# A change to a kernel

A Trainium2 kernel in raw Bass. Each change is traced through the code before it is run; then its result is given, and at the end why.

## The inputs

From the reference program:

~~~python
kernel_name = 'mk_seq_postln_d1_jaxref_r4_68da40'
~~~

The reference program's inputs, by name, type and shape:

~~~text
L0_attn_x: float32 [8, 2048, 256]
L0_attn_q_w: float32 [256, 256]
L0_attn_q_b: float32 [256]
L0_attn_k_w: float32 [256, 256]
L0_attn_k_b: float32 [256]
L0_attn_v_w: float32 [256, 256]
L0_attn_v_b: float32 [256]
L0_attn_conv_w: float32 [256, 1, 3]
L0_attn_conv_b: float32 [256]
L0_attn_out_w: float32 [256, 256]
L0_attn_out_b: float32 [256]
L0_ffn_ln_gamma: float32 [256]
L0_ffn_ln_beta: float32 [256]
L0_ffn_fc1_q: int32 [256, 1024]
L0_ffn_fc1_scales: float32 [2, 1024]
L0_ffn_fc1_bias: float32 [1024]
L0_ffn_fc2_q: int32 [1024, 256]
L0_ffn_fc2_scales: float32 [8, 256]
L0_ffn_fc2_bias: float32 [256]
~~~

## The kernel

This version passes the check below. Parts that the changes do not touch are left out, as marked.

~~~python
from contextlib import ExitStack
import concourse.bass as bass
from concourse import mybir
F32 = mybir.dt.float32
F32R = mybir.dt.float32r
I32 = mybir.dt.int32
ALU = mybir.AluOpType
ACT = mybir.ActivationFunctionType
AX = mybir.AxisListType
P = 128
B, N, C = 8, 2048, 256
H, D = 16, 16
NK = N // 2
F = 1024
QB = 512
NB = B * N // QB
BPB = N // QB
CC = C // P
FC = F // P
TT = QB // P
KB = QB // 2
KT = NK // P
G = 4
HG = H // G
KROWS = 3 * D
HALF = P // 2
VC = 2 * D
DEN = NB * H // P
STEPS = G * KT
LEAD = 12
EPS = 1e-5
QB_C, KB_C, VB_C, CB_C, GA_C, BE_C, CW_C, B1_C = 0, 2, 4, 6, 8, 10, 12, 18
NCOLS = B1_C + FC
OB_R, B2_R, S1_R, S2_R = 0, C, 2 * C, 2 * C + CC * F
NROWS = S2_R + FC * C
def build_layer(nc, x, x_c, wq_t, wk_t, wv_t, wo_t, w1_q, w2_q, cols, rows, out):
# ... lines 37 to 47 left out
    with ExitStack() as whole:
        keep = lambda name, shape, dt=F32: whole.enter_context(nc.sbuf_tensor(name, shape, dt))
        col = keep("col", [P, NCOLS])
        ident = keep("ident", [P, P])
        wo = keep("wo", [P, CC, C])
        w1_hi, w1_lo = keep("w1_hi", [P, CC, F], F32R), keep("w1_lo", [P, CC, F], F32R)
        w2_hi, w2_lo = keep("w2_hi", [P, FC, C], F32R), keep("w2_lo", [P, FC, C], F32R)
        b1 = keep("b1", [P, FC])
        ob = keep("ob", [P, TT, C])
        b2_half = keep("b2_half", [P, TT, C])
        qb_scaled = keep("qb_scaled", [P, CC])
        minus_half = keep("minus_half", [P, TT])
        with ExitStack() as until_finish:
            room = lambda name, shape, dt=F32: until_finish.enter_context(nc.sbuf_tensor(name, shape, dt, side="right"))
            q_s = [room(f"q_s{g}", [P, 2, QB], F32R) for g in range(G)]
            k_s = [room(f"k_s{g}", [P, 2, NK], F32R) for g in range(G)]
# ... lines 64 to 72 stand in the diff
            x_res = [keep(f"x_res{i}", [P, TT, C]) for i in two]
            num, rden = ([keep(f"{name}{i}", [P, CC, QB]) for i in two] for name in ("num", "rden"))
            r1, x1, hid, x1_b2_0 = (keep(name, [P, TT, C]) for name in ("r1", "x1", "hid", "x1_b2_0"))
            h_hi, h_lo = keep("h_hi", [P, CC, QB], F32R), keep("h_lo", [P, CC, QB], F32R)
            shift, var_e, rstd = ([keep(f"{name}{i}", [P, TT]) for i in range(3)] for name in ("shift", "var_e", "rstd"))
            stats = [keep(f"stats{i}", [P, TT, 6]) for i in range(3)]
# ... lines 79 to 86 left out
def stage(nc):
    ctx = ExitStack()
    sb = lambda name, shape, dt=F32: ctx.enter_context(nc.sbuf_tensor(name, shape, dt))
    ps = lambda name, shape: ctx.enter_context(nc.psum_tensor(name, shape, F32))
    sem = lambda name: ctx.enter_context(nc.semaphore(name))
    return ctx, sb, ps, sem
# ... lines 93 to 98 left out
def load_kv(sp, e, b, g):
    for h in range(2):
        for r, src in enumerate((e["k_hi_d"], e["k_lo_d"], e["k_hi_d"])):
            heads = src[b][g * HG * D:(g + 1) * HG * D, :].rearrange("(a h d) t -> h d a t", h=2, d=D)
            at = h * HALF + r * D
            sp.dma_start(e["k_s"][g][at:at + D, :, :].bitcast(F32), heads[h]).then_inc(e["kv_loaded"][g], 16)
    vs = e["v_d"][b][:, g, :].rearrange("p (a d) -> p a d", d=D)
    sp.dma_start(e["v_s"][g][:, :, :, :].rearrange("p t h c -> p (t h) c")[:, :, 0:D], vs).then_inc(e["kv_loaded"][g], 16)
def load_rows(sp, e, n, j):
    sp.dma_start(e["x_res"][j][:, :, :], e["x_blk"][n]).then_inc(e["in_loaded"][j], 16)
    for c in range(CC):
        heads = slice(c * P // D, (c + 1) * P // D)
        sp.dma_start(e["num"][j][:, c, :], e["o_d"][n][heads, 0:D, :]).then_inc(e["in_loaded"][j], 16)
def load_rden(sp, e, n, j):
    for c in range(CC):
# ... lines 114 to 233 stand in the diff
        x_t = [sb(f"x_t{j}", [P, CC, QB]) for j in range(BPB)]
        conv = [sb(f"conv{i}", [P, CC, KB]) for i in two]
        acc = [sb(f"acc{i}", [P, CC, KB]) for i in two]
        q_f = [sb(f"q_f{i}", [P, CC, QB]) for i in two]
        q_hi = [sb(f"q_hi{i}", [P, CC, QB], F32R) for i in two]
        q_lo = [sb(f"q_lo{i}", [P, CC, QB], F32R) for i in two]
        k_f = [sb(f"k_f{i}", [P, CC, KB]) for i in two]
        k_hi = [sb(f"k_hi{i}", [P, CC, KB], F32R) for i in two]
        k_lo = [sb(f"k_lo{i}", [P, CC, KB], F32R) for i in two]
# ... lines 243 to 249 stand in the diff
        q_mm, k_mm, v_mm = sem("q_mm"), sem("k_mm"), sem("v_mm")
        q_up, k_up, v_up = sem("q_up"), sem("k_up"), sem("v_up")
        hi_up, lo_up, ones_up = sem("hi_up"), sem("lo_up"), sem("ones_up")
        begun = sem("sp_begun1")
        ST = 5 * 16
        CU = 2 * CC
        block = ctx.enter_context(nc.Block())
        def each_block(eng, body):
            with eng.Fori(0, B - 1) as b:
                for j in range(BPB):
                    body(b, j)
            for j in range(BPB):
                body(B - 1, j)
        @block.sync
        def _(sp):
            def load(b, j):
# ... lines 266 to 272 stand in the diff
                by_row = lambda a: a.rearrange("(c p) n -> p c n", p=P)
                sp.dma_start(by_row(q_hi_d[m]), q_hi[i][:, :, :].bitcast(F32)).then_inc(stored[i], 16)
                sp.dma_start(by_row(q_lo_d[m]), q_lo[i][:, :, :].bitcast(F32)).then_inc(stored[i], 16)
                keys = slice(j * KB, (j + 1) * KB)
                sp.dma_start(by_row(k_hi_d[b])[:, :, keys], k_hi[i][:, :, :].bitcast(F32)).then_inc(stored[i], 16)
                sp.dma_start(by_row(k_lo_d[b])[:, :, keys], k_lo[i][:, :, :].bitcast(F32)).then_inc(stored[i], 16)
                tiles = slice(j * KB // P * HG * D, (j + 1) * KB // P * HG * D)
                sp.dma_start(v_d[b][:, :, tiles], v_f[i][:, :, :, :].rearrange("p g t x -> p g (t x)")).then_inc(stored[i], 16)
            sp.sem_inc(begun, 1)
            for given in (conv_up, *stored):
                sp.sem_inc(given, 1)
# ... lines 284 to 293 stand in the diff
                    sp.wait_ge(q_mm, 1 + CC * m + 2 * CC)
                    sp.wait_ge(begun, 1)
                    sp.wait_ge(conv_up, 1 + CU * m + (2 * CU if j + 1 < BPB else CU))
                    sp.wait_ge(begun, 1)
                    load(b + 1, j)
                    store(b, j)
# ... lines 300 to 309 stand in the diff
        def _(pe):
            def products(b, j):
                m, i = BPB * b + j, j % 2
                pe.wait_ge(x_loaded[j], 16 * (b + 1))
                for h in range(CC):
                    pe.wait_ge(q_up, CC * m + h + 1)
                    for c in range(CC):
                        last = pe.matmul(q_ps[i][h][:, :], wq[:, c, h * P:(h + 1) * P], x_t[j][:, c, :],
                                         start=c == 0, stop=c == CC - 1)
                    last.then_inc(q_mm, 1)
                pe.wait_ge(conv_up, 1 + CU * m + CU)
                pe.wait_ge(k_up, 1 + CC * m)
                for h in range(CC):
                    for c in range(CC):
                        last = pe.matmul(k_ps[i][:, h, :], wk[:, c, h * P:(h + 1) * P], conv[i][:, c, :],
                                         start=c == 0, stop=c == CC - 1)
                last.then_inc(k_mm, 1)
# ... lines 327 to 341 stand in the diff
                                         bias=qb_scaled[:, h:h + 1], scale=float(D) ** -0.5).then_inc(q_up, 1)
                act.wait_ge(k_mm, m + 1)
                for h in range(CC):
                    nc.scalar.activation(k_f[i][:, h, :], k_ps[i][:, h, :], ACT.Identity,
                                         bias=col[:, KB_C + h:KB_C + h + 1]).then_inc(k_up, 1)
# ... lines 347 to 354 stand in the diff
            def convolve(b, j):
                m, i = BPB * b + j, j % 2
                dve.wait_ge(conv_up, 1 + CU * m)
                dve.wait_ge(v_mm, 1 + m)
                dve.wait_ge(x_loaded[j], 16 * (b + 1))
                w = lambda c, k: col[:, CW_C + 3 * c + k:CW_C + 3 * c + k + 1]
                for c in range(CC):
                    dve.tensor_scalar(acc[0][:, c, :], x_t[j][:, c, 0:QB:2], w(c, 1), col[:, CB_C + c:CB_C + c + 1],
                                      ALU.mult, ALU.add).then_inc(acc_up, 1)
                for c in range(CC):
                    dve.wait_ge(acc_up, 2 * CC * m + c + 1)
                    dve.scalar_tensor_tensor(out=acc[1][:, c, :], in0=x_t[j][:, c, 1:QB:2], scalar=w(c, 2),
                                             in1=acc[0][:, c, :], op0=ALU.mult, op1=ALU.add).then_inc(acc_up, 1)
                for c in range(CC):
                    dve.wait_ge(acc_up, 2 * CC * m + CC + c + 1)
                    dve.scalar_tensor_tensor(out=conv[i][:, c, 1:KB], in0=x_t[j][:, c, 1:QB - 1:2], scalar=w(c, 0),
                                             in1=acc[1][:, c, 1:KB], op0=ALU.mult, op1=ALU.add).then_inc(conv_up, 1)
                    if j == 0:
                        dve.tensor_copy(conv[i][:, c, 0:1], acc[1][:, c, 0:1]).then_inc(conv_up, 1)
# ... lines 374 to 377 left out
            def upper_halves(b, j):
                m, i = BPB * b + j, j % 2
                dve.wait_ge(stored[i], 1 + BPB * ST // 2 * b + ST * (j // 2))
                dve.wait_ge(q_up, CC * m + 3 * CC)
                dve.tensor_copy(q_hi[i][:, :, :], q_f[i][:, :, :]).then_inc(hi_up, 1)
                dve.wait_ge(k_up, 1 + CC * m + 2 * CC)
# ... lines 384 to 389 stand in the diff
                    convolve(b + (j + 1) // BPB, (j + 1) % BPB)
                    upper_halves(b, j)
            for j in range(BPB):
# ... lines 393 to 400 stand in the diff
                    pool.wait_ge(stored[i], 1 + BPB * ST // 2 * b + ST * (j // 2))
                    pool.wait_ge(hi_up, 2 * m + 1)
                    pool.tensor_tensor(q_lo[i][:, :, :], q_f[i][:, :, :], q_hi[i][:, :, :].bitcast(F32),
                                       ALU.subtract).then_inc(lo_up, 1)
                    pool.wait_ge(hi_up, 2 * m + 2)
                    pool.tensor_tensor(k_lo[i][:, :, :], k_f[i][:, :, :], k_hi[i][:, :, :].bitcast(F32),
                                       ALU.subtract).then_inc(lo_up, 1)
def attention(nc, e):
    o_d, all_dens, all_rdens, ident, q_s, k_s, v_s, q_loaded, kv_loaded = (
        e[k] for k in ("o_d", "all_dens", "all_rdens", "ident", "q_s", "k_s", "v_s", "q_loaded", "kv_loaded"))
    x_res, num, rden, r1, x1, hid, h_hi, h_lo, shift, stats, mv, var_e, rstd, wo, ob, b2_half, minus_half = (
        e[k] for k in ("x_res", "num", "rden", "r1", "x1", "hid", "h_hi", "h_lo", "shift", "stats", "mv", "var_e", "rstd",
                       "wo", "ob", "b2_half", "minus_half"))
# ... lines 414 to 419 stand in the diff
        RING = 3
        probs = [sb(f"probs{i}", [P, HG, QB]) for i in two]
        half_max = [sb(f"half_max{i}", [P, 2, 2 * TT, 2]) for i in two]
        neg_max = [sb(f"neg_max{i}", [P, TT * HG]) for i in two]
        max_row = [sb(f"max_row{i}", [TT * HG, P], F32R) for i in two]
        o_sb = [sb(f"o_sb{i}", [P, QB]) for i in two]
        dens = [sb(f"dens{k}", [P, QB]) for k in range(DEN - 1)]
        score_ps = [ps(f"score_ps{i}", [P, QB]) for i in range(RING)]
        first_ps = [ps(f"first_ps{i}", [P, 2, NK // 2]) for i in two]
        pv_ps = ps("pv_ps", [P, QB])
        m_loaded = [sem(f"m_loaded{g}") for g in groups]
        o_stored = [sem(f"o_stored{i}") for i in two]
        first_mm, first_used, maxed, turned, row_up = (
            sem(n) for n in ("first_mm", "first_used", "maxed", "max_turned", "row_up"))
# ... lines 434 to 439 stand in the diff
        ROWS_AT = STEPS - 5
        FIRSTS = 2 * STEPS * NB
        TURN = (2 * KT - LEAD) % KT
        AFTER = TURN + 2
        def bank(s, u):
            return score_ps[(4 * s + u + (s - AFTER + KT) // KT) % RING]
        assert (4 * STEPS + G) % RING == 0
        block = ctx.enter_context(nc.Block())
        @block.sync
        def _(sp):
            def load_max(n, g):
                sp.wait_ge(row_up, 1 + G * n + g + 1)
                sp.wait_ge(begun, 1)
                for h in half_rows:
                    at = h * HALF + KROWS
                    row = q_s[g][at:at + 1, :, :].rearrange("p a (t q) -> p (a t) q", t=TT)
                    sp.dma_start(row.bitcast(F32), max_row[g % 2][h * 2 * TT:(h + 1) * 2 * TT, :].bitcast(F32))\
                        .then_inc(m_loaded[g], 16)
            def one_block(n, refill, next_kv):
                for g in groups:
# ... lines 460 to 479 left out
                    sp.wait_ge(o_up, 1 + G * n + g + 1)
# ... lines 481 to 483 left out
            sp.sem_inc(begun, 1)
            for given in (*o_stored, *m_loaded, o_up, row_up, ht_mm, hlo_up, r1_up, x1b_up, hid_up):
                sp.sem_inc(given, 1)
            for g in groups[1:]:
                load_kv(sp, e, 0, g)
# ... lines 489 to 494 stand in the diff
            for j in range(BPB - 1):
                one_block(BPB * (B - 1) + j, True, None)
            for i in two:
                sp.wait_ge(o_stored[i], 1 + OS * (DEN - 1) * P // H * G // 2)
            for k in range(DEN - 1):
# ... lines 500 to 510 left out
        def _(pe):
            def first(n, part, u):
# ... lines 513 to 523 left out
                done = pe.matmul(first_ps[keys][:, h, :], q_s[g][at, a, t * P:(t + 1) * P],
# ... lines 525 to 546 left out
            def weigh(n, s):
                g, t = s // KT, s % KT
                if t == 0:
                    pe.wait_ge(o_up, 1 + G * n + g)
                pe.wait_ge(exped, 4 * (STEPS * n + s + 1) + RING)
                for h in range(HG):
                    last = pe.matmul(pv_ps[h * VC:(h + 1) * VC, :], v_s[g][:, t, h, :], probs[s % 2][:, h, :],
                                     start=t == 0, stop=t == KT - 1)
                last.then_inc(pv_done, 1)
            def first_rows(t):
                if t == 0:
                    pe.wait_ge(attn_up, 1)
                    pe.wait_ge(first_used, FIRSTS + 1)
                for c in range(CC):
                    last = pe.matmul(first_ps[0][:, t // 2, t % 2 * C:(t % 2 + 1) * C], num[0][:, c, t * P:(t + 1) * P],
# ... lines 562 to 567 stand in the diff
                for c in range(CC):
                    for t in range(TT):
                        last = pe.transpose(first_ps[1][:, c, t * P:(t + 1) * P], hid[:, t, c * P:(c + 1) * P], ident[:, :])
                    last.then_inc(ht_mm, 1)
            def one_block(n, more):
                for s in range(STEPS):
# ... lines 574 to 581 left out
                    if follow:
                        score(n, s + 1, 2, more)
                    if ahead:
                        first(n, s + LEAD, 2)
                        first(n, s + LEAD, 3)
                    if follow:
                        score(n, s + 1, 3, more)
# ... lines 589 to 594 stand in the diff
            pe.sem_inc(exped, RING)
            for part in range(LEAD):
                for u in range(4):
                    first(0, part, u)
                if part - LEAD == TURN - KT:
                    turn_max(0, part - LEAD)
# ... lines 601 to 607 left out
        def _(act):
            def exps(n, s):
                n, s = (n + 1, 0) if s == STEPS else (n, s)
                k = STEPS * n + s
                act.wait_ge(pv_done, k + 1)
                for u in range(HG):
                    act.wait_ge(scored, 4 * k + u + 1)
                    nc.scalar.activation(probs[s % 2][:, u, :], bank(s, u)[:, :], ACT.Exp).then_inc(exped, 1)
            def one_block(n, more):
                for s in range(STEPS):
                    if more or s + 1 < STEPS:
                        exps(n, s + 1)
                    if s % KT == KT - 1:
                        g = s // KT
                        act.wait_ge(o_stored[g % 2], 1 + OS * 2 * n + OS * (g // 2))
                        act.wait_ge(pv_done, STEPS * n + s + 1 + 2)
                        nc.scalar.activation(o_sb[g % 2][:, :], pv_ps[:, :], ACT.Copy).then_inc(o_up, 1)
            act.sem_inc(pv_done, 2)
            exps(0, 0)
            with act.Fori(0, NB - 1) as n:
                one_block(n, True)
            one_block(NB - 1, False)
            act.wait_ge(shifted[1], 1)
            for t in range(TT):
                nc.scalar.activation(hid[:, t, :], x1[:, t, :], ACT.Identity, bias=shift[1][:, t:t + 1],
                                     scale=rstd[1][:, t:t + 1]).then_inc(hid_up, 1)
            for c in range(CC):
                act.wait_ge(ht_mm, 1 + c + 1)
                nc.scalar.activation(h_hi[:, c, :], first_ps[1][:, c, :], ACT.Copy).then_inc(hhi_up, 1)
        @block.vector
        def _(dve):
# ... lines 639 to 650 left out
            def rows(n, s):
                g = (s - TURN) // KT + 1
                n, g = (n + 1, 0) if g == G else (n, g)
                slot, full = (g - 2, n + 1) if g >= 2 else (g + 2, n)
# ... lines 655 to 657 left out
            def first_statistics(k, src):
# ... lines 659 to 664 left out
                dve.tensor_scalar(var_e[k][:, :], mv[k][:, :, 1], EPS, None, ALU.add).then_inc(st[k], 1)
# ... lines 666 to 671 left out
            for part in range(LEAD):
                maxima(0, part)
                if part - LEAD == TURN - KT:
                    rows(0, part - LEAD)
            with dve.Fori(0, NB - 1) as n:
                one_block(n, True)
            one_block(NB - 1, False)
# ... lines 679 to 684 stand in the diff
                dve.tensor_tensor(r1[:, 2 * a:2 * a + 2, :], first_ps[0][:, a, :].rearrange("p (t c) -> p t c", c=C),
                                  x_res[0][:, 2 * a:2 * a + 2, :], ALU.add).then_inc(r1_up, 1)
            dve.wait_ge(r1_up, 1 + 2)
            first_statistics(0, r1)
            dve.wait_ge(pw[0], 1)
            for t in range(TT):
                dve.tensor_scalar(x1[:, t, :], r1[:, t, :], mv[0][:, t, 0:1], rstd[0][:, t:t + 1],
                                  ALU.subtract, ALU.mult).then_inc(x1_up, 1)
# ... lines 693 to 695 left out
            dve.scalar_tensor_tensor(out=shift[1][:, :], in0=mv[1][:, :, 0], scalar=-1.0, in1=rstd[1][:, :],
                                     op0=ALU.mult, op1=ALU.mult).then_inc(shifted[1], 1)
            for c in range(CC):
                dve.wait_ge(hhi_up, c + 1)
                dve.tensor_tensor(h_lo[:, c, :], first_ps[1][:, c, :], h_hi[:, c, :].bitcast(F32), ALU.subtract)\
# ... lines 701 to 706 stand in the diff
                pool.tensor_tensor(x_res[j][:, :, :], x_res[j][:, :, :], ob[:, :, :], ALU.add).then_inc(xob_up, 1)
            for k in two:
                pool.wait_ge(st[k], 2 * TT + 1)
                pool.tensor_tensor(rstd[k][:, :], var_e[k][:, :], minus_half[:, :], ALU.pow).then_inc(pw[k], 1)
            pool.wait_ge(x1_up, TT)
            pool.tensor_tensor(e["x1_b2_0"][:, :, :], x1[:, :, :], b2_half[:, :, :], ALU.add).then_inc(x1b_up, 1)
def finish(nc, e):
    x_blk, out_blk, o_d, rden_d, all_dens, all_rdens, ident, wo = (
        e[k] for k in ("x_blk", "out_blk", "o_d", "rden_d", "all_dens", "all_rdens", "ident", "wo"))
    w1_hi, w1_lo, w2_hi, w2_lo, b1, ob, b2_half, minus_half = (
# ... lines 717 to 722 left out
    ctx, sb, ps, sem = stage(nc)
    with ctx:
        two = range(2)
# ... lines 726 to 748 left out
        block = ctx.enter_context(nc.Block())
# ... lines 750 to 768 left out
        def _(sp):
            def body(r):
                n = r.n
                if r.has(0) and r.has(2):
                    sp.wait_ge(r1_up, 2 * n + 3)
                    sp.wait_ge(sp_begun, 1)
                    load_rows(sp, e, n + 2, r.buf(2))
                    load_rden(sp, e, n + 2, r.buf(2))
                if r.has(-2):
                    sp.wait_ge(y_up, 1 + TT * n - TT)
                    sp.wait_ge(sp_begun, 1)
                    sp.dma_start(out_blk[n - 2], y_out[r.buf(-2)][:, :, :]).then_inc(out_stored[r.buf(-2)], 16)
            sp.sem_inc(sp_begun, 1)
            for given in out_stored:
                sp.sem_inc(given, 1)
            sp.dma_start(dens[:, :], all_dens[DEN - 1]).then_inc(den_loaded, 16)
            def last_rden():
                sp.wait_ge(rden_up, 1)
                sp.dma_start(all_rdens[DEN - 1], dens[:, :]).then_inc(rden_stored, 16)
                sp.wait_ge(rden_stored, 16)
            rounds(sp, body, last_rden)
            for j in two:
                sp.wait_ge(out_stored[j], 1 + 16 * NB // 2)
        @block.tensor
        def _(pe):
            def project_out(n, j):
                pe.wait_ge(attn_up, n + 1)
                pe.wait_ge(r1_up, 1 + 2 * n)
                for t in range(TT):
                    for c in range(CC):
                        last = pe.matmul(proj_ps[t // 2][:, t % 2, :], num[j][:, c, t * P:(t + 1) * P], wo[:, c, :],
# ... lines 800 to 802 left out
            def turn_hidden(n):
                pe.wait_ge(hid_up, 1 + TT * n + TT)
                pe.wait_ge(hlo_up, 1 + CC * n)
                for c in range(CC):
                    for t in range(TT):
                        last = pe.transpose(ht_ps[c][:, t * P:(t + 1) * P], hid[:, t, c * P:(c + 1) * P], ident[:, :])
                    last.then_inc(ht_mm, 1)
            def fc1(n, f):
# ... lines 811 to 815 left out
                for i, (w, h, c) in enumerate(pairs):
                    last = pe.matmul(fc1_ps[f % 2][:, :], w[:, c, cut], h[:, c, :], start=i == 0,
                                     stop=i == len(pairs) - 1)
                last.then_inc(fc1_mm, 1)
            def fc2(n, j, part):
# ... lines 821 to 823 left out
                t, half = part // 2, part % 2
                cut = slice(t * P, (t + 1) * P)
                for f in range(half * FC // 2, (half + 1) * FC // 2):
                    for i, (a, w) in enumerate(((a_hi, w2_hi), (a_hi, w2_lo), (a_lo, w2_hi))):
                        last = pe.matmul(fc2_ps[t // 2][:, t % 2, :], a[j][:, f, cut], w[:, f, :],
# ... lines 829 to 847 left out
        def _(act):
            def hidden_hi(n):
                act.wait_ge(fc1_mm, 1 + FC * n)
                for c in range(CC):
                    act.wait_ge(ht_mm, 1 + CC * n + c + 1)
                    nc.scalar.activation(h_hi[:, c, :], ht_ps[c][:, :], ACT.Copy).then_inc(hhi_up, 1)
            def silu(n, f):
                act.wait_ge(alo_up, FC * n + f + 1)
                act.wait_ge(fc1_mm, 1 + FC * n + f + 1)
                nc.scalar.activation(act_f[f % RING][:, :], fc1_ps[f % 2][:, :], ACT.Silu,
                                     bias=b1[:, f:f + 1]).then_inc(act_up, 1)
            def normalise(n, k, src, dst, up):
                act.wait_ge(shifted[k], n + 1)
                for t in range(TT):
                    nc.scalar.activation(dst[:, t, :], src[:, t, :], ACT.Identity, bias=shift[k][:, t:t + 1],
                                         scale=rstd[k][:, t:t + 1]).then_inc(up, 1)
            def body(r):
                n = r.n
                for f in range(FC):
                    if r.has(0):
                        silu(n, f)
                    if f == 2 and r.has(-2):
                        act.wait_ge(out_stored[r.buf(-2)], 1 + 16 * r.pair(-2))
                        normalise(n - 2, 2, r3, y_out[r.buf(-2)], y_up)
                    if f == 4 and r.has(1):
                        act.wait_ge(ht_mm, 1 + CC * n + CC)
                        normalise(n + 1, 1, x1, hid, hid_up)
                if r.has(1):
                    hidden_hi(n + 1)
            act.sem_inc(act_up, 2)
            act.sem_inc(y_up, 1)
            rounds(act, body)
# ... lines 880 to 961 left out
        def _(pool):
            def root(n, k):
                pool.wait_ge(st[k], SN * (n + 1))
                pool.tensor_tensor(rstd[k][:, :], var_e[k][:, :], minus_half[:, :], ALU.pow).then_inc(pw[k], 1)
            def lower(n, j, f):
                pool.wait_ge(ahi_up, FC * n + f + 1)
                pool.tensor_tensor(a_lo[j][:, f, :], act_f[f % RING][:, :], a_hi[j][:, f, :].bitcast(F32), ALU.subtract)\
                    .then_inc(alo_up, 1)
            def body(r):
                n = r.n
                tile = (lambda f: lower(n, r.buf(0), f)) if r.has(0) else (lambda f: None)
                tile(0)
                if r.has(-2):
                    root(n - 2, 2)
                if r.has(1):
                    root(n + 1, 0)
                tile(1)
                tile(2)
                if r.has(1):
                    root(n + 1, 1)
                tile(3)
                if r.has(2):
                    j = r.buf(2)
                    pool.wait_ge(in_loaded[j], LD * (r.pair(2) + 1))
                    pool.tensor_tensor(num[j][:, :, :], num[j][:, :, :], rden[j][:, :, :], ALU.mult).then_inc(attn_up, 1)
                tile(4)
                if r.has(2):
                    pool.tensor_tensor(x_in[j][:, :, :], x_in[j][:, :, :], ob[:, :, :], ALU.add).then_inc(xob_up, 1)
                tile(5)
                if r.has(1):
                    pool.wait_ge(x1_up, TT * n + 2 * TT)
                    pool.tensor_tensor(x1_b2[r.buf(1, UNROLL)][:, :, :], x1[:, :, :], b2_half[:, :, :], ALU.add)\
                        .then_inc(x1b_up, 1)
                tile(6)
                tile(7)
            rounds(pool, body)
# ... lines 998 to 1006 left out
    cols = np.concatenate([by_channel(v) for v in (L0_attn_q_b, L0_attn_k_b, L0_attn_v_b, L0_attn_conv_b,
                                                   L0_ffn_ln_gamma, L0_ffn_ln_beta)]
                          + [conv_w, by_channel(L0_ffn_fc1_bias)], axis=1)
    rows = np.concatenate([np.asarray(v).reshape(1, -1) for v in (L0_attn_out_b, L0_ffn_fc2_bias, L0_ffn_fc1_scales,
                                                                  L0_ffn_fc2_scales)], axis=1)
# ... lines 1012 to 1027 left out
~~~

## The check

Each version is built for the chip and then run in the instruction-level simulator with its race detector on. The run must end, and the outputs must be finite and agree with the reference within bounds. A version can fail by a data race, a semaphore race, a deadlock, NaN or inf, wrong values, a read of memory that it has not written, or a refusal by the build. The simulator fills memory that was never written with NaN and refuses most reads of bytes that still belong to an earlier tile. The race detector takes semaphore waits and drains, with what follows from them, as order. Queue order serves between TensorE's matmuls and transposes, except in the row-tile case below; on another engine it does not order a compute instruction's write after an earlier compute instruction's read, whatever the distance. It also counts as data races, when nothing orders them, two engines on one PSUM bank and 32-partition quadrant, reads included; two matmuls from different row tiles of one tiling mode into one bank and quadrant; and two Pool instructions in which different Q7 cores both read or both write the same 16 partitions, the cores being counted from each operand's start partition. A wait on an engine's compute instruction covers its earlier compute instructions. Most reads of SBUF or PSUM bytes last written under another tensor's name are refused, padding included.

## Change 1, to the kernel above

~~~diff
--- before.py
+++ after.py
@@ -64,9 +64,11 @@
             v_s = [room(f"v_s{g}", [P, KT, HG, VC]) for g in range(G)]
             q_loaded = [until_finish.enter_context(nc.semaphore(f"q_loaded{g}")) for g in range(G)]
             kv_loaded = [until_finish.enter_context(nc.semaphore(f"kv_loaded{g}")) for g in range(G)]
+            w_int, w_s = room("w_int", [P, CC, F], I32), room("w_s", [P, CC, F])
+            w1_f = room("w1_f", [P, CC, F])
+            w_loaded = until_finish.enter_context(nc.semaphore("w_loaded"))
             with ExitStack() as until_attention:
                 wq, wk, wv = (until_attention.enter_context(nc.sbuf_tensor(n, [P, CC, C], F32, side="right")) for n in ("wq", "wk", "wv"))
-                setup(nc, locals())
                 project(nc, locals())
             two = range(2)
             mark = lambda name: whole.enter_context(nc.semaphore(name))
@@ -114,120 +116,21 @@
         heads = slice(c * P // D, (c + 1) * P // D)
         each_row = e["rden_d"][n][heads, :].unsqueeze(1).to_broadcast([P // D, D, QB])
         sp.dma_start(e["rden"][j][:, c, :], each_row).then_inc(e["in_loaded"][j], 16)
-def setup(nc, e):
-    col, ident, wo, b1, ob, b2_half = (e[k] for k in ("col", "ident", "wo", "b1", "ob", "b2_half"))
-    qb_scaled, minus_half = e["qb_scaled"], e["minus_half"]
-    ctx, sb, ps, sem = stage(nc)
-    with ctx:
-        row = sb("row", [1, S1_R])
-        w1_int, w2_int = sb("w1_int", [P, CC, F], I32), sb("w2_int", [P, FC, C], I32)
-        w1_s, w2_s = sb("w1_s", [P, CC, F]), sb("w2_s", [P, FC, C])
-        w1_f, w2_f = sb("w1_f", [P, CC, F]), sb("w2_f", [P, FC, C])
-        w1_g = sb("w1_g", [P, CC, F])
-        ones, half = sb("ones", [P, P]), sb("half", [1, P])
-        vb_wide = sb("vb_wide", [P, CC, P])
-        ob_ps, b2_ps, b1_ps = ps("ob_ps", [P, C]), ps("b2_ps", [P, C]), ps("b1_ps", [P, FC])
-        small_loaded, w1_loaded, w2_loaded, wo_loaded, wqkv_loaded = (
-            sem(n) for n in ("small_loaded", "w1_loaded", "w2_loaded", "wo_loaded", "wqkv_loaded"))
-        consts, masked, vb_up, bias_up = (sem(n) for n in ("consts", "masked", "vb_up", "bias_up"))
-        w1_up, w2_up, scaled, full_up, hi_up, b1_done = (
-            sem(n) for n in ("w1_up", "w2_up", "w2_scaled", "full_up", "w_hi_up", "b1_done"))
-        FH = FC // 2
-        pieces = ([(w1_g[:, c, :], e["w1_hi"][:, c, :], e["w1_lo"][:, c, :]) for c in range(CC)]
-                  + [tuple(w[:, k:k + FH, :] for w in (w2_f, e["w2_hi"], e["w2_lo"])) for k in (0, FH)])
-        block = ctx.enter_context(nc.Block())
-        @block.sync
-        def _(sp):
-            by_row = lambda a: a.rearrange("(a p) n -> p a n", p=P)
-            sp.dma_start(col[:, :], e["cols"]).then_inc(small_loaded, 16)
-            sp.dma_start(w1_int[:, :, :], by_row(e["w1_q"])).then_inc(w1_loaded, 16)
-            for c in range(CC):
-                scales = e["rows"][:, S1_R + c * F:S1_R + (c + 1) * F]
-                sp.dma_start(w1_s[:, c, :], scales.to_broadcast([P, F])).then_inc(w1_loaded, 16)
-            sp.dma_start(row[:, :], e["rows"][:, 0:S1_R]).then_inc(small_loaded, 16)
-            sp.dma_start(w2_int[:, :, :], by_row(e["w2_q"])).then_inc(w2_loaded, 16)
-            for k in (0, FH):
-                scales = e["rows"][:, S2_R + k * C:S2_R + (k + FH) * C]
-                sp.dma_start(w2_s[:, k:k + FH, :].rearrange("p a n -> p (a n)"), scales.to_broadcast([P, FH * C]))\
-                    .then_inc(w2_loaded, 16)
-            sp.dma_start(wo[:, :, :], by_row(e["wo_t"])).then_inc(wo_loaded, 16)
-            for name in ("wq", "wk", "wv"):
-                sp.dma_start(e[name][:, :, :], by_row(e[name + "_t"])).then_inc(wqkv_loaded, 16)
-            sp.wait_ge(wqkv_loaded, 3 * 16)
-        @block.gpsimd
-        def _(pool):
-            pool.memset(ones[:, :], 1.0).then_inc(consts, 1)
-            pool.memset(half[:, :], 0.5).then_inc(consts, 1)
-            pool.memset(minus_half[:, :], -0.5).then_inc(consts, 1)
-            pool.memset(ident[:, :], 0.0).then_inc(masked, 1)
-            pool.wait_ge(masked, 1)
-            pool.affine_select(out=ident[:, :], in_=ident[:, :], compare_op=ALU.not_equal, fill=1.0, base=0,
-                               pattern=[[-1, P]], channel_multiplier=1).then_inc(masked, 1)
-            pool.wait_ge(masked, 2)
-            for g in range(G):
-                for h in range(2):
-                    pool.memset(e["k_s"][g][h * HALF + 2 * D:(h + 1) * HALF, :, :].bitcast(F32), 1.0)\
-                        .then_inc(masked, 1)
-            pool.wait_ge(masked, 2 + 2 * G)
-            for i, (full, hi, lo) in enumerate(pieces):
-                pool.wait_ge(hi_up, i + 1)
-                pool.tensor_tensor(lo, full, hi.bitcast(F32), ALU.subtract)
-        @block.scalar
-        def _(act):
-            act.wait_ge(w2_loaded, 3 * 16)
-            for k in (0, FH):
-                nc.scalar.activation(w2_s[:, k:k + FH, :], w2_s[:, k:k + FH, :], ACT.Copy, scale=0.5)\
-                    .then_inc(scaled, 1)
-        @block.tensor
-        def _(pe):
-            pe.wait_ge(consts, 3)
-            pe.wait_ge(small_loaded, 2 * 16)
-            pe.matmul(b2_ps[:, :], half[:, :], row[:, B2_R:B2_R + C], start=True, stop=True).then_inc(bias_up, 1)
-            pe.wait_ge(w1_up, CC)
-            for f in range(FC):
-                for c in range(CC):
-                    last = pe.matmul(b1_ps[:, f:f + 1], w1_f[:, c, f * P:(f + 1) * P], col[:, BE_C + c:BE_C + c + 1],
-                                     start=c == 0, stop=c == CC - 1)
-            last.then_inc(b1_done, 1)
-            pe.wait_ge(vb_up, CC)
-            pe.wait_ge(wo_loaded, 16)
-            for c in range(CC):
-                pe.matmul(ob_ps[:, :], vb_wide[:, c, :], wo[:, c, :], start=c == 0, stop=False)
-            pe.matmul(ob_ps[:, :], ones[0:1, :], row[:, OB_R:OB_R + C], start=False, stop=True).then_inc(bias_up, 1)
-        @block.vector
-        def _(dve):
-            dve.wait_ge(consts, 3)
-            dve.wait_ge(small_loaded, 2 * 16)
-            for c in range(CC):
-                dve.tensor_scalar(vb_wide[:, c, :], ones[:, :], col[:, VB_C + c:VB_C + c + 1], None,
-                                  ALU.mult).then_inc(vb_up, 1)
-            dve.tensor_scalar(qb_scaled[:, :], col[:, QB_C:QB_C + CC], float(D) ** -0.5, None, ALU.mult)
-            dve.wait_ge(w1_loaded, (1 + CC) * 16)
-            for c in range(CC):
-                dve.scalar_tensor_tensor(out=w1_f[:, c, :], in0=w1_int[:, c, :], scalar=-128.0, in1=w1_s[:, c, :],
-                                         op0=ALU.add, op1=ALU.mult).then_inc(w1_up, 1)
-            for c in range(CC):
-                dve.wait_ge(w1_up, c + 1)
-                dve.tensor_scalar(w1_g[:, c, :], w1_f[:, c, :], col[:, GA_C + c:GA_C + c + 1], None,
-                                  ALU.mult).then_inc(full_up, 1)
-            for c in range(CC):
-                dve.wait_ge(full_up, c + 1)
-                dve.tensor_copy(pieces[c][1], pieces[c][0]).then_inc(hi_up, 1)
-            for i, k in enumerate((0, FH)):
-                dve.wait_ge(scaled, i + 1)
-                dve.scalar_tensor_tensor(out=w2_f[:, k:k + FH, :], in0=w2_int[:, k:k + FH, :], scalar=-128.0,
-                                         in1=w2_s[:, k:k + FH, :], op0=ALU.add, op1=ALU.mult).then_inc(full_up, 1)
-            for i in range(CC, CC + 2):
-                dve.wait_ge(full_up, i + 1)
-                dve.tensor_copy(pieces[i][1], pieces[i][0]).then_inc(hi_up, 1)
-            dve.wait_ge(bias_up, 2)
-            dve.tensor_copy(b2_half[:, :, :], b2_ps[:, :].unsqueeze(1).to_broadcast([P, TT, C]))
-            dve.tensor_copy(ob[:, :, :], ob_ps[:, :].unsqueeze(1).to_broadcast([P, TT, C]))
-            dve.wait_ge(b1_done, 1)
-            dve.tensor_tensor(b1[:, :], b1_ps[:, :], col[:, B1_C:B1_C + FC], ALU.add)
+def load_w1(sp, e):
+    sp.dma_start(e["w_int"][:, :, :], e["w1_q"].rearrange("(a p) n -> p a n", p=P)).then_inc(e["w_loaded"], 16)
+    for c in range(CC):
+        scales = e["rows"][:, S1_R + c * F:S1_R + (c + 1) * F]
+        sp.dma_start(e["w_s"][:, c, :], scales.to_broadcast([P, F])).then_inc(e["w_loaded"], 16)
+def load_w2(sp, e):
+    sp.dma_start(e["w_int"][:, :, :].rearrange("p c n -> p (c n)").rearrange("p (a n) -> p a n", n=C),
+                 e["w2_q"].rearrange("(a p) n -> p a n", p=P)).then_inc(e["w_loaded"], 16)
+    for c in range(CC):
+        scales = e["rows"][:, S2_R + c * F:S2_R + (c + 1) * F]
+        sp.dma_start(e["w_s"][:, c, :], scales.to_broadcast([P, F])).then_inc(e["w_loaded"], 16)
 def project(nc, e):
     x_cols, col, wq, wk, wv, qb_scaled, v_s = (e[k] for k in ("x_cols", "col", "wq", "wk", "wv", "qb_scaled", "v_s"))
     q_hi_d, q_lo_d, k_hi_d, k_lo_d, v_d = (e[k] for k in ("q_hi_d", "q_lo_d", "k_hi_d", "k_lo_d", "v_d"))
+    ident, wo, ob, b2_half, minus_half, k_s = (e[k] for k in ("ident", "wo", "ob", "b2_half", "minus_half", "k_s"))
     ctx, sb, ps, sem = stage(nc)
     with ctx:
         two = range(2)
@@ -243,7 +146,13 @@
         v_f = [sb(f"v_f{i}", [P, G, KB // P, HG * D]) for i in two]
         q_ps = [[ps(f"q_ps{i}_{c}", [P, QB]) for c in range(CC)] for i in two]
         k_ps = [ps(f"k_ps{i}", [P, CC, KB]) for i in two]
-        v_ps = [ps(f"v_ps{i}", [P, KB // P, C]) for i in two]
+        v_ps = ps("v_ps", [P, KB // P, C])
+        bias_ps = ps("bias_ps", [P, 2, C])
+        row = sb("row", [1, S1_R])
+        ones, half = sb("ones", [P, P]), sb("half", [1, P])
+        vb_wide = sb("vb_wide", [P, CC, P])
+        col_loaded, wqkv_loaded, ob_loaded = (sem(n) for n in ("col_loaded", "wqkv_loaded", "ob_loaded"))
+        consts, masked, qb_up, vb_up, bias_up = (sem(n) for n in ("consts", "masked", "qb_up", "vb_up", "bias_up"))
         x_loaded = [sem(f"x_loaded{j}") for j in range(BPB)]
         stored = [sem(f"stored{i}") for i in two]
         acc_up, conv_up = sem("acc_up"), sem("conv_up")
@@ -266,7 +175,7 @@
                 sp.dma_start(x_t[j][:, :, :], x_cols[b][:, :, j * QB:(j + 1) * QB]).then_inc(x_loaded[j], 16)
             def store(b, j):
                 m, i = BPB * b + j, j % 2
-                done = 2 * m + 7
+                done = 2 * m + 5
                 sp.wait_ge(lo_up, done)
                 sp.wait_ge(v_up, done)
                 sp.wait_ge(begun, 1)
@@ -284,10 +193,17 @@
             sp.sem_inc(k_up, 1 + CC)
             sp.sem_inc(v_mm, 2)
             sp.sem_inc(q_mm, 1 + CC)
-            sp.sem_inc(lo_up, 5)
-            sp.sem_inc(v_up, 5)
-            for j in range(BPB):
+            sp.sem_inc(lo_up, 3)
+            sp.sem_inc(v_up, 3)
+            by_row = lambda a: a.rearrange("(a p) n -> p a n", p=P)
+            load(0, 0)
+            sp.dma_start(col[:, :], e["cols"]).then_inc(col_loaded, 16)
+            for name in ("wq", "wk", "wv"):
+                sp.dma_start(e[name][:, :, :], by_row(e[name + "_t"])).then_inc(wqkv_loaded, 16)
+            for j in range(1, BPB):
                 load(0, j)
+            sp.dma_start(row[:, :], e["rows"][:, 0:S1_R]).then_inc(ob_loaded, 16)
+            sp.dma_start(wo[:, :, :], by_row(e["wo_t"])).then_inc(ob_loaded, 16)
             with sp.Fori(0, B - 1) as b:
                 for j in range(BPB):
                     m = BPB * b + j
@@ -300,10 +216,13 @@
             for i in two:
                 sp.wait_ge(stored[i], 1 + ST * BPB // 2)
             sp.wait_ge(ones_up, G)
+            sp.wait_ge(masked, 2 + 2 * G)
             load_kv(sp, e, 0, 0)
             load_q(sp, e, 0, 0)
             for j in range(BPB):
                 store(B - 1, j)
+                if j == 0:
+                    load_w1(sp, e)
             for i in two:
                 sp.wait_ge(stored[i], 1 + ST * NB // 2)
         @block.tensor
@@ -327,15 +246,23 @@
                 pe.wait_ge(v_up, 3 + 2 * m)
                 for t in range(KB // P):
                     for c in range(CC):
-                        last = pe.matmul(v_ps[i][:, t, :], conv[i][:, c, t * P:(t + 1) * P], wv[:, c, :],
+                        last = pe.matmul(v_ps[:, t, :], conv[i][:, c, t * P:(t + 1) * P], wv[:, c, :],
                                          start=c == 0, stop=c == CC - 1)
                 last.then_inc(v_mm, 1)
+            pe.wait_ge(wqkv_loaded, 3 * 16)
             each_block(pe, products)
+            pe.wait_ge(consts, 3)
+            pe.wait_ge(ob_loaded, 2 * 16)
+            pe.matmul(bias_ps[:, 1, :], half[:, :], row[:, B2_R:B2_R + C], start=True, stop=True).then_inc(bias_up, 1)
+            pe.wait_ge(vb_up, CC)
+            for c in range(CC):
+                pe.matmul(bias_ps[:, 0, :], vb_wide[:, c, :], wo[:, c, :], start=c == 0, stop=False)
+            pe.matmul(bias_ps[:, 0, :], ones[0:1, :], row[:, OB_R:OB_R + C], start=False, stop=True).then_inc(bias_up, 1)
         @block.scalar
         def _(act):
             def products_out(b, j):
                 m, i = BPB * b + j, j % 2
-                act.wait_ge(lo_up, 3 + 2 * m)
+                act.wait_ge(lo_up, 1 + 2 * m)
                 for h in range(CC):
                     act.wait_ge(q_mm, 1 + CC * m + h + 1 + CC)
                     nc.scalar.activation(q_f[i][:, h, :], q_ps[i][h][:, :], ACT.Identity,
@@ -347,8 +274,9 @@
                 act.wait_ge(stored[i], 1 + BPB * ST // 2 * b + ST * (j // 2))
                 act.wait_ge(v_mm, 1 + m + 2)
                 nc.scalar.activation(v_f[i][:, :, :, :].rearrange("p g t x -> p t g x"),
-                                     v_ps[i][:, :, :].rearrange("p t (g x) -> p t g x", g=G), ACT.Copy).then_inc(v_up, 2)
+                                     v_ps[:, :, :].rearrange("p t (g x) -> p t g x", g=G), ACT.Copy).then_inc(v_up, 2)
             act.sem_inc(q_up, 2 * CC)
+            act.wait_ge(qb_up, 1)
             each_block(act, products_out)
         @block.vector
         def _(dve):
@@ -384,6 +312,12 @@
                 dve.tensor_copy(k_hi[i][:, :, :], k_f[i][:, :, :]).then_inc(hi_up, 1)
             for g in range(G):
                 dve.memset(v_s[g][:, :, :, :], 1.0).then_inc(ones_up, 1)
+            dve.wait_ge(col_loaded, 16)
+            dve.tensor_scalar(qb_scaled[:, :], col[:, QB_C:QB_C + CC], float(D) ** -0.5, None, ALU.mult).then_inc(qb_up, 1)
+            dve.wait_ge(consts, 3)
+            for c in range(CC):
+                dve.tensor_scalar(vb_wide[:, c, :], ones[:, :], col[:, VB_C + c:VB_C + c + 1], None,
+                                  ALU.mult).then_inc(vb_up, 1)
             convolve(0, 0)
             with dve.Fori(0, B - 1) as b:
                 for j in range(BPB):
@@ -393,8 +327,23 @@
                 if j + 1 < BPB:
                     convolve(B - 1, j + 1)
                 upper_halves(B - 1, j)
+            dve.wait_ge(bias_up, 2)
+            dve.tensor_copy(b2_half[:, :, :], bias_ps[:, 1, :].unsqueeze(1).to_broadcast([P, TT, C]))
+            dve.tensor_copy(ob[:, :, :], bias_ps[:, 0, :].unsqueeze(1).to_broadcast([P, TT, C]))
         @block.gpsimd
         def _(pool):
+            pool.memset(ones[:, :], 1.0).then_inc(consts, 1)
+            pool.memset(half[:, :], 0.5).then_inc(consts, 1)
+            pool.memset(minus_half[:, :], -0.5).then_inc(consts, 1)
+            pool.memset(ident[:, :], 0.0).then_inc(masked, 1)
+            pool.wait_ge(masked, 1)
+            pool.affine_select(out=ident[:, :], in_=ident[:, :], compare_op=ALU.not_equal, fill=1.0, base=0,
+                               pattern=[[-1, P]], channel_multiplier=1).then_inc(masked, 1)
+            pool.wait_ge(masked, 2)
+            for g in range(G):
+                for h in range(2):
+                    pool.memset(k_s[g][h * HALF + 2 * D:(h + 1) * HALF, :, :].bitcast(F32), 1.0).then_inc(masked, 1)
+            pool.wait_ge(masked, 2 + 2 * G)
             with pool.Fori(0, B) as b:
                 for j in range(BPB):
                     m, i = BPB * b + j, j % 2
@@ -414,6 +363,8 @@
     in_loaded, st, pw, shifted, attn_up, xob_up, proj_mm, r1_up, x1_up, x1b_up, hid_up, ht_mm, hhi_up, hlo_up = (
         e[k] for k in ("in_loaded", "st", "pw", "shifted", "attn_up", "xob_up", "proj_mm", "r1_up", "x1_up", "x1b_up",
                        "hid_up", "ht_mm", "hhi_up", "hlo_up"))
+    col, b1, w_int, w_s, w1_f, w_loaded = (e[k] for k in ("col", "b1", "w_int", "w_s", "w1_f", "w_loaded"))
+    w1_hi, w1_lo, w2_hi, w2_lo = (e[k] for k in ("w1_hi", "w1_lo", "w2_hi", "w2_lo"))
     ctx, sb, ps, sem = stage(nc)
     with ctx:
         two, groups = range(2), range(G)
@@ -434,6 +385,7 @@
         scored, exped, pv_done, o_up = (sem(n) for n in ("scored", "exped", "pv_done", "o_up"))
         den_loaded, rden_up, rden_stored = sem("early_den_loaded"), sem("early_rden_up"), sem("early_rden_stored")
         begun = sem("sp_begun2")
+        w_up, w_used, b1_mm = sem("w_up"), sem("w_used"), sem("b1_mm")
         QL, KVL, ML, OS = 6 * 16, 7 * 16, 2 * 16, 16
         half_rows = range(2)
         LD = (1 + 2 * CC) * 16
@@ -489,6 +441,8 @@
                 load_q(sp, e, 0, g)
                 if g == 1:
                     load_max(0, 0)
+            sp.wait_ge(w_used, 1)
+            load_w2(sp, e)
             with sp.Fori(0, B - 1) as b:
                 for j in range(BPB):
                     one_block(BPB * b + j, True, b + 1 if j == BPB - 1 else None)
@@ -562,6 +516,14 @@
                                      wo[:, c, :], start=c == 0, stop=c == CC - 1)
                 if t % 2:
                     last.then_inc(proj_mm, 1)
+            def hidden_bias():
+                pe.wait_ge(w_used, 1)
+                pe.wait_ge(first_used, FIRSTS + 2)
+                for f in range(FC):
+                    for c in range(CC):
+                        last = pe.matmul(first_ps[1][:, 0, f:f + 1], w1_f[:, c, f * P:(f + 1) * P],
+                                         col[:, BE_C + c:BE_C + c + 1], start=c == 0, stop=c == CC - 1)
+                last.then_inc(b1_mm, 1)
             def first_hidden():
                 pe.wait_ge(first_used, FIRSTS + 2)
                 pe.wait_ge(hid_up, 1 + TT)
@@ -589,6 +551,8 @@
                     weigh(n, s)
                     if s % KT == TURN and (more or s + KT < STEPS):
                         turn_max(n, s)
+                    if not more and s == STEPS - LEAD + 1:
+                        hidden_bias()
                     if not more and ROWS_AT <= s < ROWS_AT + TT:
                         first_rows(s - ROWS_AT)
             pe.sem_inc(first_used, 2)
@@ -679,6 +643,8 @@
             dve.wait_ge(den_loaded, 16 * (DEN - 1))
             for k in range(DEN - 1):
                 dve.reciprocal(dens[k][:, :], dens[k][:, :]).then_inc(rden_up, 1)
+            dve.wait_ge(b1_mm, 1)
+            dve.tensor_tensor(b1[:, :], first_ps[1][:, 0, 0:FC], col[:, B1_C:B1_C + FC], ALU.add)
             dve.wait_ge(xob_up, 1)
             for a in two:
                 dve.wait_ge(proj_mm, a + 1)
@@ -701,6 +667,41 @@
                     .then_inc(hlo_up, 1)
         @block.gpsimd
         def _(pool):
+            pool.wait_ge(w_loaded, 3 * 16)
+            for c in range(CC):
+                pool.tensor_scalar(w1_f[:, c, :], w_int[:, c, :], -128.0, 1.0, ALU.add, ALU.mult).then_inc(w_up, 1)
+            for c in range(CC):
+                pool.wait_ge(w_up, c + 1)
+                pool.tensor_tensor(w1_f[:, c, :], w1_f[:, c, :], w_s[:, c, :], ALU.mult).then_inc(w_up, 1)
+            for c in range(CC):
+                pool.wait_ge(w_up, CC + c + 1)
+                pool.tensor_tensor(w_s[:, c, :], w1_f[:, c, :], col[:, GA_C + c:GA_C + c + 1].to_broadcast([P, F]),
+                                   ALU.mult).then_inc(w_up, 1)
+            for c in range(CC):
+                pool.wait_ge(w_up, 2 * CC + c + 1)
+                pool.tensor_copy(w1_hi[:, c, :], w_s[:, c, :]).then_inc(w_up, 1)
+            for c in range(CC):
+                pool.wait_ge(w_up, 3 * CC + c + 1)
+                pool.tensor_tensor(w1_lo[:, c, :], w_s[:, c, :], w1_hi[:, c, :].bitcast(F32), ALU.subtract).then_inc(w_up, 1)
+            pool.wait_ge(w_up, 5 * CC)
+            pool.sem_inc(w_used, 1)
+            FH = FC // CC
+            pool.wait_ge(w_loaded, 2 * 3 * 16)
+            for c in range(CC):
+                pool.tensor_scalar(w_int[:, c, :].bitcast(F32), w_int[:, c, :], -128.0, 0.5, ALU.add, ALU.mult)\
+                    .then_inc(w_up, 1)
+            for c in range(CC):
+                pool.wait_ge(w_up, 5 * CC + c + 1)
+                pool.tensor_tensor(w_s[:, c, :], w_int[:, c, :].bitcast(F32), w_s[:, c, :], ALU.mult).then_inc(w_up, 1)
+            for c in range(CC):
+                pool.wait_ge(w_up, 6 * CC + c + 1)
+                pool.tensor_copy(w2_hi[:, c * FH:(c + 1) * FH, :].rearrange("p a n -> p (a n)"), w_s[:, c, :])\
+                    .then_inc(w_up, 1)
+            for c in range(CC):
+                pool.wait_ge(w_up, 7 * CC + c + 1)
+                half = slice(c * FH, (c + 1) * FH)
+                pool.tensor_tensor(w2_lo[:, half, :].rearrange("p a n -> p (a n)"), w_s[:, c, :],
+                                   w2_hi[:, half, :].rearrange("p a n -> p (a n)").bitcast(F32), ALU.subtract).then_inc(w_up, 1)
             for j in two:
                 pool.wait_ge(in_loaded[j], LD)
                 pool.tensor_tensor(num[j][:, :, :], num[j][:, :, :], rden[j][:, :, :], ALU.mult).then_inc(attn_up, 1)
~~~

### Trace

1. Hunks in order.
- `build_layer` gains right-side `w_int`, `w_s`, `w1_f` and semaphore `w_loaded`; the `setup` call goes.
- `setup` becomes `load_w1`/`load_w2`.
- `project` unpacks constants; `v_ps` goes from two banks to one; `bias_ps`, `row`, `ones`, `half`, `vb_wide` and new semaphores arrive.
- SP: `done` becomes 2m+5, the `lo_up`/`v_up` seeds become 3, loads are reordered, a `masked` wait and `load_w1` are added.
- PE: `wqkv_loaded` wait, bias matmuls. ACT: `lo_up` at 1+2m, `qb_up` wait. DVE: `qb_scaled`, `vb_wide`, bias copies. Pool: the constants.
- `attention`: `w_up`, `w_used`, `b1_mm`; SP runs `load_w2`; PE runs `hidden_bias`; DVE writes `b1`; Pool dequantises.

2. SBUF, project stage, bytes per partition. Left: 104+512+2048+16384+16384+32+4096+4096+8+16 = 43680. Right: q_s 16384, k_s 32768, v_s 16384, new 24576, wq/wk/wv 6144 = 96256. Stage: x_t 16384, conv and acc 8192, q_* 24576, k_* 12288, v_f 4096, row 2048, ones and half 1024, vb_wide 1024 = 69632. Sum 209568, against about 208 KiB.

3. SBUF, attention. Left keeps 43680, plus x_res 8192, num/rden 16384, r1/x1/hid/x1_b2_0 16384, h_hi/h_lo 8192, statistics about 528 = 49680. Right, without wq/wk/wv, 90112. Stage: probs 16384, half_max 256, neg_max 128, max_row 1024, o_sb 4096, dens 3×2048 = 28032. Sum 211504, leaving about 1,300. Rounding the 16-byte tiles to 32 costs about 200. Lines 79 to 86 are left out; `mv` is counted at 96. The printed tensors fit, narrowly.

4. PSUM in project: q_ps 4, k_ps 2, v_ps 1, bias_ps 1 (2×256×4 = 2048 bytes), total 8 banks. Exactly full.

5. Does single `v_ps` get overwritten early? After k copies `v_up` = 3+2k. PE waits `3 + 2 * m`: m=0 needs 3 (the seed), m=1 needs 5 (copy 0), m=31 needs 65 (31 copies). So ACT has read every earlier block. ACT's copy m waits `v_mm` at m+3 with seed 2, hence product m. No cycle between these two waits: copy m−1 needs product m−1, not product m. The wait that had allowed two buffers now allows one.

6. `lo_up` = 3 + 2 per block. The store waits 2m+5, so block m is complete: 5 at m=0, 67 at m=31. ACT waits 1+2m, giving m−1 blocks finished, which protects `q_f[i]` of block m−2. At m=0 Pool cannot add before ACT passes, as its work follows `hi_up`, itself after `q_up`; only the SP seed meets that wait.

7. Waits removed with `setup`, and their replacements. `col`: DVE waits `col_loaded` before `qb_scaled` and `convolve`, and ACT follows through `qb_up`. wq/wk/wv: PE waits 48. `wo` and `row`: PE waits `ob_loaded` 32. `ones`/`half`: PE and DVE wait `consts` 3. The k_s fill covers rows 32–63 of each half, while `load_kv` writes rows 0–47, an overlap at 32–47; `sp.wait_ge(masked, 2 + 2 * G)` precedes the first `load_kv`, so the fill comes first.

8. `bias_ps` holds two groups in one bank. Does the second start damage the first? The b2 group is finished in one matmul; the later `start=True` clears bits, not data, per the Trainium skill's PSUM page, so column block 1 survives. The ob group then accumulates in its own columns. DVE reads after `bias_up` 2, and nothing on PE follows. The K=1 and K=128 operands all start at partition 0, so no second row tile appears.

9. `load_w1` writes w_int/w_s, which nothing else uses in project; Pool waits `w_loaded` 48. SP issues `load_w2` after `w_used`, which Pool raises after `w_up` 10, so both readers of w_int and w_s have finished; Pool's wait at 48 has been passed too, so the second three increments cannot meet it. The next wait is 96. SP's stall depends only on DMAs already issued: no deadlock.

10. Pool chain, CC=2: `w_up` 1–2 convert, 3–4 multiply by scale, 5–6 gamma into w_s, 7–8 hi, 9–10 lo; each stage waits its predecessor's count, so in-place rewrites and the overwrite of the scales are ordered. Second half 11–18. Writing `w_int[...].bitcast(F32)` over its own int32 is elementwise at equal size, under the same name. Layout: FH = 4, 4×256 = 1024 = F, and the scale slices agree. Factor 0.5 sits in the second operation, replacing ACT's scaling. Pool operands are all in SBUF and start at partition 0. Legal.

11. Could `hidden_bias` hit first_ps[1] in use? STEPS = 32, so it runs in the last block at s=21. `first(n, s+LEAD)` would issue its last part, 31, at s=19; the exact guard is left out. The wait at FIRSTS+2 (seed 2, then two per part) means all maxima were read. Might DVE need a later PE step? The last `turn_max` is at s=20 (20+8 < 32; s=28 is excluded), already issued. DVE can finish.

12. Within `hidden_bias`, each column has start then accumulate before the next column's start; a later clear leaves finished data. It reads `w1_f`, finished at `w_up` 4 and not written again, after `w_used`.

13. DVE reads first_ps[1] after `b1_mm`, placed after the reciprocals, so the rden chain that `first_rows` needs is not delayed. `first_hidden` rewrites this bank after `hid_up`, which follows `shifted[1]`, a later DVE instruction; a wait on it covers the `b1` read. `first_rows` and the r1 reads use first_ps[0], other banks.

14. `b1`, w2_lo and ob have no closing increment of their own; they are consumed in the next stage, past a block's end. The removed `setup` likewise left its last writes to that boundary, but the boundary's code is not printed.

15. Weighing: counts, orders and values are consistent. The riskiest new access is the matmul into `first_ps[1]`, closed by `pe.wait_ge(first_used, FIRSTS + 2)` and, on the far side, by the `shifted[1]`–`hid_up` chain. The tight attention space is the residual doubt. The forecast is that the version will pass.

Verdict before the run: it passes the check (chance of passing: 79 in 100).

### Result

The version passed the check. It also gave the right result on a Trainium2 chip.

## Why change 1 passed

A near version failed with a data race:

~~~text
RaceCondition: Serialization hazard (Pool instruction with Q7 core 2 writing SBUF partitions 32-47 then Pool instruction with Q7 core 0 writing SBUF partitions 32-47): the earlier instruction is Pool instruction #10 and engine Pool is only synchronized with Pool instructions through #8 when the current instruction issues; two Q7 cores both reading, or both writing, the same 16 SBUF partitions at the same time can corrupt data and hang the Pool engine (seen on trn2 hardware). Make the Pool engine wait for the earlier instruction's completion before it issues the current one.
Earlier instruction:
[cut]
~~~

From that version to this one:

~~~diff
--- before.py
+++ after.py
@@ -340,7 +340,9 @@
             pool.affine_select(out=ident[:, :], in_=ident[:, :], compare_op=ALU.not_equal, fill=1.0, base=0,
                                pattern=[[-1, P]], channel_multiplier=1).then_inc(masked, 1)
+            pool.wait_ge(masked, 2)
             for g in range(G):
                 for h in range(2):
                     pool.memset(k_s[g][h * HALF + 2 * D:(h + 1) * HALF, :, :].bitcast(F32), 1.0).then_inc(masked, 1)
+            pool.wait_ge(masked, 2 + 2 * G)
             with pool.Fori(0, B) as b:
                 for j in range(BPB):
~~~

The moved Pool constants change start partition in mid-stream. `pool.affine_select` writes `ident` from partition 0, so its Q7 core 2 writes partitions 32-47. `k_s[g][h * HALF + 2 * D:(h + 1) * HALF, :, :]` starts at 32 or 96, and at 32 core 0 writes 32-47. The tensors differ, but two cores write the same 16 partitions.

The rule comes from the message and the check: two Pool instructions in which different cores write the same 16 partitions need a wait on completion or an explicit drain between them. The Trainium skill adds that consecutive Pool instructions are not a barrier between the cores.

`pool.wait_ge(masked, 2)` supplies that order here: the `ident` memset and the `affine_select` give one increment each. The near version lacked it. Its message gives cores 2 and 0 on 32-47 and Pool synchronized through #8 only; the pair is likely the `affine_select` and the first `k_s` memset.

`pool.wait_ge(masked, 2 + 2 * G)`, which is 10 after 2 + 8 increments, guards the other side, where `q_lo` is written from partition 0 again. Its absence alone was not run. Memsets starting at 32 and 96 share no partitions, and equal starts keep the same core. The removed `setup` had both waits.

The trace in hindsight. The forecast was right. One step has a false detail: step 14 says that `w2_lo` has no closing increment, but its writes carry `.then_inc(w_up, 1)`, the counts 17 and 18 of step 10; no printed wait asks for them. The decisive hazard was not examined: step 7 uses `sp.wait_ge(masked, 2 + 2 * G)` for the SP loads and does not mention Pool's two waits on `masked`. Step 10's start at partition 0 holds for the dequantising chain it describes, but the `k_s` memsets in `project` start at 32 and 96. The counts recheck: 209568 and 211504 bytes, eight PSUM banks, `lo_up` 67, `w_up` 10 and 18. Step 3 rests on the left-out size of `mv` and an estimate of rounding; step 11 on the left-out `first` guard and `first_used` increments; step 14 on an unprinted boundary. The pass settles the space doubt and, for this check, those in steps 11 and 14.

To carry over. When Pool instructions are moved or their start partition changes, map each operand's cores from its own start partition, and look for a completion wait or an explicit drain wherever different cores write the same 16 partitions, even in different tensors.
